# Loading the first attention units' query and key stacks earlier, around the expert phase, and starting the first score pass before the expert outputs are drained

A Trainium2 kernel in raw Bass, reviewed for correctness before it was run.

## The reference

~~~python
import numpy as np
import jax
import jax.numpy as jnp
def _softmax(x, axis=-1):
    return jax.nn.softmax(x, axis=axis)
def _gelu(x):
    return jax.nn.gelu(x, approximate=True)
def _silu(x):
    return jax.nn.silu(x)
def _sigmoid(x):
    return jax.nn.sigmoid(x)
def _layernorm(x, axis=-1, eps=1e-05):
    m = jnp.mean(x, axis=axis, keepdims=True)
    v = jnp.var(x, axis=axis, keepdims=True)
    return (x - m) / jnp.sqrt(v + eps)
def _scatter_add(tgt, idx, src, axis=0):
    return tgt.at[idx].add(src)
def _segment_sum(src, seg, n):
    return jax.ops.segment_sum(src, seg, n)
kernel_name = 'mk_recurrent_d1_jaxref_r4_e8a0e9'
def setup_inputs(seed: int=0):
    np.random.seed(seed)
    _w = jnp.asarray
    def _L0_attn_setup():
        import jax, jax.numpy as jnp
        import numpy as np
        N_HEAD = 16
        WINDOW = 128
        CAUSAL = False
        def _window_attention(x, w_in, b_in, w_out, b_out):
            B, T, D = x.shape
            H = N_HEAD
            hd = D // H
            scale = 1.0 / jnp.sqrt(jnp.float32(hd))
            qkv = jnp.einsum('btd,ed->bte', x, w_in) + b_in
            q, k, v = jnp.split(qkv, 3, axis=-1)
            q = q.reshape(B, T, H, hd).transpose(0, 2, 1, 3)
            k = k.reshape(B, T, H, hd).transpose(0, 2, 1, 3)
            v = v.reshape(B, T, H, hd).transpose(0, 2, 1, 3)
            scores = jnp.einsum('bhqd,bhkd->bhqk', q, k) * scale
            idx = jnp.arange(T)
            diff = idx[:, None] - idx[None, :]
            if CAUSAL:
                allowed = (diff >= 0) & (diff <= WINDOW)
            else:
                allowed = jnp.abs(diff) <= WINDOW
            NEG = jnp.float32(-1e+30)
            scores = jnp.where(allowed[None, None, :, :], scores, NEG)
            attn = jax.nn.softmax(scores, axis=-1)
            ctx = jnp.einsum('bhqk,bhkd->bhqd', attn, v)
            ctx = ctx.transpose(0, 2, 1, 3).reshape(B, T, D)
            out = jnp.einsum('btd,ed->bte', ctx, w_out) + b_out
            return x + out
        key = jax.random.key(seed)
        ks = jax.random.split(key, 5)
        B, T, D = (1, 1024, 256)
        x = jax.random.normal(ks[0], (B, T, D), dtype=jnp.float32)
        w_in = jax.random.normal(ks[1], (3 * D, D), dtype=jnp.float32) * 0.02
        b_in = jax.random.normal(ks[2], (3 * D,), dtype=jnp.float32) * 0.02
        w_out = jax.random.normal(ks[3], (D, D), dtype=jnp.float32) * 0.02
        b_out = jax.random.normal(ks[4], (D,), dtype=jnp.float32) * 0.02
        return {'x': x, 'w_in': w_in, 'b_in': b_in, 'w_out': w_out, 'b_out': b_out}
    _L0_attn_in = _L0_attn_setup()
    def _L0_ffn_setup():
        import jax, jax.numpy as jnp
        import numpy as np
        B, S, H, I, E = (2, 1024, 256, 128, 8)
        key = jax.random.key(seed)
        ks = jax.random.split(key, 5)
        scale_h = 1.0 / np.sqrt(H)
        scale_i = 1.0 / np.sqrt(I)
        return {'hidden_states': jax.random.normal(ks[0], (B, S, H), dtype=jnp.float32), 'gate_w': jax.random.normal(ks[1], (E, H), dtype=jnp.float32) * scale_h, 'w_gate': jax.random.normal(ks[2], (E, I, H), dtype=jnp.float32) * scale_h, 'w_up': jax.random.normal(ks[3], (E, I, H), dtype=jnp.float32) * scale_h, 'w_down': jax.random.normal(ks[4], (E, H, I), dtype=jnp.float32) * scale_i}
    _L0_ffn_in = _L0_ffn_setup()
    _d = {'L0_attn_x': _L0_attn_in['x'], 'L0_attn_w_in': _L0_attn_in['w_in'], 'L0_attn_b_in': _L0_attn_in['b_in'], 'L0_attn_w_out': _L0_attn_in['w_out'], 'L0_attn_b_out': _L0_attn_in['b_out'], 'L0_ffn_gate_w': _L0_ffn_in['gate_w'], 'L0_ffn_w_gate': _L0_ffn_in['w_gate'], 'L0_ffn_w_up': _L0_ffn_in['w_up'], 'L0_ffn_w_down': _L0_ffn_in['w_down']}
    _x0 = _d['L0_attn_x']
    _d['L0_attn_x'] = jax.random.normal(jax.random.fold_in(jax.random.key(seed), 1), (16, 512, 256), dtype=_x0.dtype)
    del _x0
    return _d
def reference(L0_attn_x, L0_attn_w_in, L0_attn_b_in, L0_attn_w_out, L0_attn_b_out, L0_ffn_gate_w, L0_ffn_w_gate, L0_ffn_w_up, L0_ffn_w_down):
    def _L0_attn_ref(x, w_in, b_in, w_out, b_out):
        import jax, jax.numpy as jnp
        import numpy as np
        N_HEAD = 16
        WINDOW = 128
        CAUSAL = False
        def _window_attention(x, w_in, b_in, w_out, b_out):
            B, T, D = x.shape
            H = N_HEAD
            hd = D // H
            scale = 1.0 / jnp.sqrt(jnp.float32(hd))
            qkv = jnp.einsum('btd,ed->bte', x, w_in) + b_in
            q, k, v = jnp.split(qkv, 3, axis=-1)
            q = q.reshape(B, T, H, hd).transpose(0, 2, 1, 3)
            k = k.reshape(B, T, H, hd).transpose(0, 2, 1, 3)
            v = v.reshape(B, T, H, hd).transpose(0, 2, 1, 3)
            scores = jnp.einsum('bhqd,bhkd->bhqk', q, k) * scale
            idx = jnp.arange(T)
            diff = idx[:, None] - idx[None, :]
            if CAUSAL:
                allowed = (diff >= 0) & (diff <= WINDOW)
            else:
                allowed = jnp.abs(diff) <= WINDOW
            NEG = jnp.float32(-1e+30)
            scores = jnp.where(allowed[None, None, :, :], scores, NEG)
            attn = jax.nn.softmax(scores, axis=-1)
            ctx = jnp.einsum('bhqk,bhkd->bhqd', attn, v)
            ctx = ctx.transpose(0, 2, 1, 3).reshape(B, T, D)
            out = jnp.einsum('btd,ed->bte', ctx, w_out) + b_out
            return x + out
        return _window_attention(x, w_in, b_in, w_out, b_out)
    def _L0_ffn_ref(hidden_states, gate_w, w_gate, w_up, w_down):
        import jax, jax.numpy as jnp
        import numpy as np
        B, S, H, I, E = (2, 1024, 256, 128, 8)
        b, s, h = hidden_states.shape
        x = hidden_states.reshape(-1, h)
        logits = x @ gate_w.T
        top_v = jnp.max(logits, axis=-1)
        sel = jnp.argmax(logits, axis=-1)
        rw = jax.nn.sigmoid(top_v)
        out = jnp.zeros_like(x)
        n_exp = gate_w.shape[0]
        for e in range(n_exp):
            mask = (sel == e).astype(x.dtype)
            xs = x * (rw * mask)[:, None]
            g = xs @ w_gate[e].T
            u = xs @ w_up[e].T
            out = out + u * jax.nn.silu(g) @ w_down[e].T
        return out.reshape(b, s, h)
    x = L0_attn_x
    xn = _layernorm(x, axis=-1)
    s = _L0_attn_ref(xn, L0_attn_w_in, L0_attn_b_in, L0_attn_w_out, L0_attn_b_out)
    g = _silu(_L0_ffn_ref(xn, L0_ffn_gate_w, L0_ffn_w_gate, L0_ffn_w_up, L0_ffn_w_down))
    x = x + s * g
    return x
_drawn_inputs = setup_inputs
def setup_inputs(seed=0):
    import zlib
    import numpy as np
    out = dict(_drawn_inputs(seed))
    spreads = {}
    factors = {'L0_attn_w_in': 8.0, 'L0_attn_b_in': 8.0, 'L0_attn_w_out': 8.0, 'L0_attn_b_out': 8.0}
    for name, (base, spread) in spreads.items():
        noise = np.random.default_rng([zlib.crc32(name.encode()), seed]).standard_normal(out[name].shape)
        drawn = base * np.exp(spread * noise) if base else spread * noise
        out[name] = jnp.asarray(drawn.astype(out[name].dtype))
    for name, factor in factors.items():
        out[name] = (out[name] * factor).astype(out[name].dtype)
    return out
~~~

## The kernel before

This version passed the check below.

Parts that the change does not touch are left out, as marked.

~~~python
from contextlib import ExitStack
import concourse.bass as bass
from concourse import mybir
ALU = mybir.AluOpType
ACT = mybir.ActivationFunctionType
F32 = mybir.dt.float32
F32R = mybir.dt.float32r
BF16 = mybir.dt.bfloat16
I32 = mybir.dt.int32
U32 = mybir.dt.uint32
AX_X = mybir.AxisListType.X
P = 128
NEG = -1e30
EPS = 1e-5
PRODUCTS = ((0, 0), (0, 1), (1, 0))
def build(nc, x, w_qkv_t, b_in, w_out_t, b_out, gate_t, w_gate_t, w_up_t, w_down_t, out):
    SEQS, T, D = x.shape
    E, _, I = w_gate_t.shape
    HEADS = 16
    HD = D // HEADS
    N = SEQS * T
    TILES = N // P
    QT = T // P
    DC = D // P
    UNIT_HEADS = HEADS // 2
    PAIRS = UNIT_HEADS // 2
    SCALE = 1.0 / HD ** 0.5
    FT = TILES + E
    FG = FT // 4
    ROWS = FT * P
# ... lines 31 to 33 left out
    xn_dram = nc.dram_tensor("xn_scratch", [SEQS, P, QT, D], F32).ap()
    sorted_dram = nc.dram_tensor("sorted_scratch", [ROWS, D], F32).ap()
    y_dram = nc.dram_tensor("expert_out_scratch", [ROWS, D], F32).ap()
    parts_dram = nc.dram_tensor("parts_scratch", [2, 6, P, T], F32).ap()
    with ExitStack() as ctx:
        def sb(name, shape, dt=F32):
            return ctx.enter_context(nc.sbuf_tensor(name, shape, dt))
# ... lines 41 to 69 left out
        pad_position = sb("pad_position", [P, E], I32)
        experts_word = sb("experts_word", [P, FG], I32)
        pos4 = sb("pos4", [P, 2, 4], I32)
        x_in = sb("x_in", [P, 2, QT, D])
# ... lines 74 to 82 left out
        parts = sb("parts", [P, 4, T])
        q_stack = [sb(f"q_stack{c}", [P, UNIT_HEADS, T], F32R) for c in range(2)]
        k_stack = [w_gu[:, 0, c * PAIRS * T:(c + 1) * PAIRS * T].rearrange("p (a t) -> p a t", t=T) for c in range(2)]
        KEY_ROWS = slice(0, 6 * HD)
        MAX_ROWS = slice(6 * HD, 6 * HD + 2)
        v_stage = scores_and_values[:].rearrange("p a n -> p (a n)").rearrange("p (t h d) -> p t h d", t=QT, d=HD)
        x_next = sb("x_next", [P, QT, D])
        v_aug = [sb(f"v_aug{c}", [P, QT, UNIT_HEADS, 32]) for c in range(2)]
        neg_max = sb("neg_max", [P, 2, QT, 4])
        max_parts = sb("max_parts", [P, QT, 4, 2])
        max_t = sb("max_t", [8, T])
        probs = stage[:, 0:16 * 3 * P].rearrange("p (r h q) -> p r h q", r=4, h=4)
        raw = sb("raw", [P, 4, T])
        recip = sb("recip", [P, HEADS])
        ctx_n = sb("ctx_n", [P, QT, HEADS, HD])
        s_sum = sb("s_sum", [P, D])
        gated = x_in[:, 1]
        y_in = xn[:, 1]
        logits_t = parts
        zero_rows = ctx_n[:, 0].rearrange("p h d -> p (h d)")
        xs = [xn[:, b] for b in range(2)]
        y_out = [x_in[:, b] for b in range(2)]
        tanh_g, act_g, hid = (parts[:, n].rearrange("p (t i) -> p t i", t=4) for n in range(3))
        hid_t = sb("hid_t", [P, 2, 4 * P], F32R)
        ctx_t = hid_t[:, :, 0:DC * P].rearrange("p a (c t) -> p a c t", c=DC)
        tanh_y = raw[:, 0:2].rearrange("p a n -> p (a n)").rearrange("p (t d) -> p t d", t=4)
        ps = ctx.enter_context(nc.psum_tensor("ps", [P, 8, T], F32))
        names = """small_loaded weights_loaded weights_split consts_pool x_loaded0 x_loaded1 bn_done stats_done sd_done
            rstd_done xn_done xn_stored0 xn_stored1 rows_turned rows_hi rows_lo logits_done logits_copied logits_turned logits_kept routed route_link
            tanh_done onehot_ready counts_done positions_ready xn_again0 xn_again1 scaled padded pos_copied scattered0
            scattered1 experts_in0 experts_in1 experts_turned experts_hi experts_lo gu_done tanh_g_done act_g_done hid_done hid_turned
            hid_hi hid_lo y_done tanh_y_done y_ready y_stored0 y_stored1 next_loaded next_turned next_hi next_lo proj_done
            parts_hi parts_lo parts_written v_done v_staged v_copied stack_ready0 stack_ready1 s_done s_maxed max_hi
            max_lo max_turned max_evacuated m_ready0 m_ready1 st_done ex_done masked pv_done raw_done
            raw_turned recip_done ctx_done ctx_turned ctx_hi ctx_lo o_done sum_done gated_done residual_loaded
            residual_ready y_gathered out_ready out_stored ones_ready waits_passed""".split()
        sem = {name: ctx.enter_context(nc.semaphore(name)) for name in names}
        def carried(eng):
            eng.sem_inc(sem["waits_passed"], 1)
        def later(i, n):
            return not isinstance(i, int) or i >= n
        def product(dst, lhs, rhs, chunks, mm):
            todo = [(c, a, b) for c in range(chunks) for a, b in PRODUCTS]
            for n, (c, a, b) in enumerate(todo):
                last = mm(dst, lhs(a, c), rhs(b, c), start=(n == 0), stop=(n == len(todo) - 1))
            return last
        class Step:
            def __init__(self, i, c):
                inner = not isinstance(i, int)
                u = 2 * i + c
                self.u = u
                self.project = inner or 0 <= i <= SEQS - 2
                self.load_next = c == 0 and (inner or i <= SEQS - 3)
                self.turn = c == 1 and (inner or i <= SEQS - 3)
                self.maxima = inner or -1 <= u <= 2 * SEQS - 2
                self.maxima_end = inner or 0 <= u <= 2 * SEQS - 1
                self.probs = inner or 0 <= u <= 2 * SEQS - 1
                self.probs_end = inner or 1 <= u <= 2 * SEQS
                self.output = inner or 1 <= i <= SEQS
        OUTPUT_JOBS = [
            {1: ("turn", 0), 2: ("turn", 1), 3: ("turn", 2), 4: ("turn", 3), 5: ("back", 0), 6: ("out", 0), 7: ("back", 1)},
            {0: ("out", 1), 1: ("back", 2), 2: ("out", 2), 3: ("back", 3), 4: ("out", 3)},
        ]
        none = (None, None)
        def attention(eng, step):
            for i in (-1, 0, 1):
# ... lines 149 to 159 left out
        def store_parts(eng, c):
            for n in range(3):
                eng.dma_start(parts_dram[c, 2 * n:2 * n + 2].rearrange("b r t -> r b t"), parts[:, n:n + 2]).then_inc(
                    sem["parts_written"], 16)
        block = ctx.enter_context(nc.Block())
        @block.sync
        def _(sp):
# ... lines 167 to 175 left out
            def load_rows(i, b, first=False):
                if not first:
                    sp.wait_ge(sem["xn_done"], i - 1)
                    carried(sp)
                sp.dma_start(x_in[:, b], x_g[i]).then_inc(sem[f"x_loaded{b}"], 16)
            def store_rows(i, b):
                sp.wait_ge(sem["xn_done"], i + 1)
                carried(sp)
                sp.dma_start(xn_dram[i], xn[:, b]).then_inc(sem[f"xn_stored{b}"], 16)
            load_rows(1, 1, first=True)
# ... lines 186 to 190 left out
            store_rows(SEQS - 2, 0)
            store_rows(SEQS - 1, 1)
            sp.wait_ge(sem["weights_split"], 3)
            gu = stage[:, 0:E * DC * 2 * I].rearrange("p (e c g i) -> p g c e i", e=E, c=DC, g=2)
            for g, w in enumerate((w_gate_t, w_up_t)):
                for c in range(DC):
                    sp.dma_start(gu[:, g, c], w[:, c * P:(c + 1) * P, :].rearrange("e p i -> p e i")).then_inc(
                        sem["weights_loaded"], 16)
            dn = stage[:, E * DC * 2 * I:].rearrange("p (e n) -> p e n", e=E)
            sp.dma_start(dn, w_down_t.rearrange("e i n -> i e n")).then_inc(sem["weights_loaded"], 16)
            sp.wait_ge(sem["xn_stored0"], 8 * SEQS)
            sp.wait_ge(sem["xn_stored1"], 8 * SEQS)
            sp.wait_ge(sem["rows_turned"], SEQS)
            sp.dma_start(xn[:, 0], xn_dram[0]).then_inc(sem["xn_again0"], 16)
            sp.dma_start(xn[:, 1], xn_dram[1]).then_inc(sem["xn_again1"], 16)
            sp.dma_start(x_next[:], xn_dram[0]).then_inc(sem["next_loaded"], 16)
            with sp.Fori(1, SEQS // 2) as pair:
                for b in range(2):
                    sp.wait_ge(sem["scaled"], 2 * pair + b - 1)
                    carried(sp)
                    sp.dma_start(xn[:, b], xn_dram[2 * pair + b]).then_inc(sem[f"xn_again{b}"], 16)
            sp.wait_ge(sem["scattered0"], 8 * TILES)
            sp.wait_ge(sem["scattered1"], 8 * TILES)
            sp.wait_ge(sem["padded"], 16 * E)
            xs_dram = sorted_dram.rearrange("(k t p) d -> k p t d", p=P, t=4)
            ys_dram = y_dram.rearrange("(k t p) d -> k p t d", p=P, t=4)
            def experts_load(k, b, first=False):
                if not first:
                    sp.wait_ge(sem["experts_turned"], k - 1)
                    carried(sp)
                sp.dma_start(xs[b], xs_dram[k]).then_inc(sem[f"experts_in{b}"], 16)
            def experts_store(k, b):
                sp.wait_ge(sem["y_ready"], k + 1)
                carried(sp)
                sp.dma_start(ys_dram[k], y_out[b]).then_inc(sem[f"y_stored{b}"], 16)
            experts_load(0, 0, first=True)
            experts_load(1, 1, first=True)
            for k in range(2, 5):
                experts_load(k, k % 2)
            with sp.Fori(0, FG // 2 - 3) as pair:
                for b in range(2):
                    experts_store(2 * pair + b, b)
                    experts_load(2 * pair + b + 5, 1 - b)
            experts_store(FG - 6, 0)
            experts_load(FG - 1, 1)
            for k in range(FG - 5, FG):
                experts_store(k, k % 2)
            def store_maxima(u, g, c):
                sp.wait_ge(sem["max_evacuated"], 2 * u + g + 1)
                carried(sp)
                for h in range(4):
                    stacked = PAIRS * (h % 2) + 2 * g + h // 2
                    sp.dma_start(q_stack[c][MAX_ROWS, stacked, :].bitcast(F32), max_t[2 * h:2 * h + 2, :]).then_inc(
                        sem[f"m_ready{g}"], 16)
            def load_stack(u, g, c):
                src = parts_dram[c].rearrange("b (j d p) t -> j b d (p t)", j=2, d=HD)[:, :, :, 2 * g * T:2 * (g + 1) * T]
                for j in range(2):
                    rows, h = slice(3 * HD * j, 3 * HD * (j + 1)), PAIRS * j + 2 * g
                    for n, dst in enumerate((q_stack[c][rows, h:h + 2, :], k_stack[c][rows, 2 * g:2 * g + 2, :])):
                        sp.dma_start(dst.rearrange("r p t -> r (p t)").bitcast(F32), src[j][3 * n:3 * n + 3]).then_inc(
                            sem[f"stack_ready{g}"], 16)
            sp.wait_ge(sem["parts_written"], 96)
            load_stack(0, 0, 0)
            load_stack(0, 1, 0)
            def step(i, c, has):
                u = has.u
                if has.load_next:
                    sp.wait_ge(sem["next_turned"], 2 * (i + 2))
                    carried(sp)
                    sp.dma_start(x_next[:], xn_dram[i + 2]).then_inc(sem["next_loaded"], 16)
                if isinstance(i, int) and i == -1 and c == 0:
                    for g in range(2):
                        sp.wait_ge(sem[f"stack_ready{g}"], 64)
                        load_stack(1, g, 1)
                if has.maxima_end:
                    store_maxima(u, 1, c)
                if has.project:
                    sp.wait_ge(sem["parts_lo"], 2 * (u + 2) + 2)
                    carried(sp)
                    store_parts(sp, c)
                    sp.wait_ge(sem["parts_written"], 48 * (u + 3))
                    carried(sp)
                    sp.wait_ge(sem["st_done"], 32 * u + 16)
                    carried(sp)
                    sp.wait_ge(sem["stack_ready0"], 64 * (u + 2))
                    carried(sp)
                    load_stack(u + 2, 0, c)
                if has.maxima:
                    store_maxima(u + 1, 0, 1 - c)
                if has.project:
                    sp.wait_ge(sem["st_done"], 32 * u + 32)
                    carried(sp)
                    sp.wait_ge(sem["stack_ready1"], 64 * (u + 2))
                    carried(sp)
                    load_stack(u + 2, 1, c)
                if c == 1 and has.output:
                    sp.wait_ge(sem["out_ready"], 4 * i)
                    carried(sp)
                    sp.dma_start(out_g[i - 1], gated).then_inc(sem["out_stored"], 16)
                if c == 1 and has.probs:
                    if isinstance(i, int) and i == 0:
                        sp.wait_ge(sem["y_stored0"], 8 * FG)
                        sp.wait_ge(sem["y_stored1"], 8 * FG)
                    sp.dma_start(xn[:, 0], xn_dram[i]).then_inc(sem["residual_loaded"], 16)
                    sp.dma_start(x_in[:, 0], x_g[i]).then_inc(sem["residual_loaded"], 16)
            attention(sp, step)
            sp.wait_ge(sem["out_stored"], 16 * SEQS)
        @block.gpsimd
        def _(pool):
            g = nc.gpsimd
            g.memset(ident[:], 0.0)
            g.memset(upper_b[:], 1.0)
            g.memset(mask[:], 0.0)
            g.memset(ones_b[:], 1.0)
            for c in range(2):
                g.memset(q_stack[c][:].bitcast(F32), 0.0)
            g.memset(eps_t[:], EPS).then_inc(sem["consts_pool"], 1)
            pool.wait_ge(sem["consts_pool"], 1)
# ... lines 309 to 324 left out
            for n in range(E):
                g.indirect_dma_start(out=sorted_dram[:, :], out_offset=rows_at(pad_position[:, n:n + 1]),
                                     in_=zero_rows, in_offset=None).then_inc(sem["padded"], 16)
            def scatter(i, b, first=False):
                if not first:
                    pool.wait_ge(sem[f"scattered{b}"], 32 * (i - b))
                    carried(pool)
                g.tensor_copy(pos4[:, b], position[:, bass.ds(i * 4, 4)]).then_inc(sem["pos_copied"], 1)
                pool.wait_ge(sem["pos_copied"], i + 1)
# ... lines 334 to 336 left out
                for t in range(4):
                    g.indirect_dma_start(out=sorted_dram[:, :], out_offset=rows_at(pos4[:, b, t:t + 1]),
                                         in_=x_in[:, b, t, :], in_offset=None).then_inc(sem[f"scattered{b}"], 16)
            scatter(0, 0, first=True)
            scatter(1, 1, first=True)
            with pool.Fori(1, SEQS // 2) as pair:
                scatter(2 * pair, 0)
                scatter(2 * pair + 1, 1)
            pool.wait_ge(sem["gu_done"], FG)
            for c in range(2):
                last = g.memset(k_stack[c][P - 32:P].bitcast(F32), 1.0)
            last.then_inc(sem["ones_ready"], 1)
            pool.wait_ge(sem["ones_ready"], 1)
            pool.wait_ge(sem["small_loaded"], 96)
            pool.wait_ge(sem["y_stored0"], 8 * FG)
            pool.wait_ge(sem["y_stored1"], 8 * FG)
            def step(i, c, has):
                u = has.u
                for n in range(8):
# ... lines 356 to 386 left out
                    if kind == "out" and has.output:
                        pool.wait_ge(sem["gated_done"], 4 * (i - 1) + t + 1)
                        carried(pool)
                        g.tensor_tensor(gated[:, t], gated[:, t], x_in[:, 0, t], ALU.add).then_inc(sem["out_ready"], 1)
                    if c == 1 and n >= 6 and has.probs:
                        if n == 6:
                            if later(i, 1):
                                pool.wait_ge(sem["y_gathered"], 64 * i)
                                carried(pool)
                            g.tensor_copy(pos4[:, 0], position[:, bass.ds(i * 4, 4)]).then_inc(sem["pos_copied"], 1)
# ... lines 397 to 401 left out
                        for t in (0, 1) if n == 6 else (2, 3):
                            g.indirect_dma_start(out=y_in[:, t, :], out_offset=None, in_=y_dram[:, :],
                                                 in_offset=rows_at(pos4[:, 0, t:t + 1])).then_inc(sem["y_gathered"], 16)
            attention(pool, step)
        @block.scalar
        def _(act):
# ... lines 408 to 446 left out
            def part_hi(w, c, n, first=False):
                act.wait_ge(sem["proj_done"], 2 * w + n + 1)
                if n == 0 and not first:
                    act.wait_ge(sem["parts_written"], 48 * w)
                col = 2 * n + c
                a.activation(parts[:, 1 + n].bitcast(F32R), ps[:, 7, :], ACT.Identity,
# ... lines 453 to 456 left out
            for w in range(2):
# ... lines 458 to 460 left out
                store_parts(act, w)
            act.wait_ge(sem["parts_written"], 96)
            def two_banks(b):
                return ps[:, b:b + 2, :].rearrange("p b (t n) -> p (b t) n", t=2)
            def experts_hi(k, b, first=False):
                act.wait_ge(sem["experts_turned"], k + 1)
                if not first:
                    act.wait_ge(sem["gu_done"], k - 1)
                a.activation(xt[b][:, 0], ps[:, 0:2, :], ACT.Copy).then_inc(sem["experts_hi"], 1)
            def gate_tanh(k, first=False):
                act.wait_ge(sem["gu_done"], k + 1)
                if not first:
                    act.wait_ge(sem["hid_done"], k)
                a.activation(tanh_g, two_banks(2)[:, :, 0:I], ACT.Tanh, scale=0.5).then_inc(sem["tanh_g_done"], 1)
            def hid_hi(k, first=False):
# ... lines 476 to 479 left out
            def result_tanh(k, first=False):
                act.wait_ge(sem["y_done"], k + 1)
                if not first:
                    act.wait_ge(sem["y_ready"], k)
                a.activation(tanh_y, two_banks(5), ACT.Tanh, scale=0.5).then_inc(sem["tanh_y_done"], 1)
            experts_hi(0, 0, first=True)
# ... lines 486 to 541 left out
        def _(dve):
# ... lines 543 to 550 left out
            for c in range(2):
                v.memset(v_aug[c][:], 1.0)
            def split(dst, src):
                link(v.tensor_copy(dst(0), src))
                return v.tensor_tensor(dst(1), src, dst(0).bitcast(F32), ALU.subtract)
            dve.wait_ge(sem["weights_loaded"], 48)
            split(lambda h: w_gl[:, h], stage_gate).then_inc(sem["weights_split"], 1)
            split(lambda h: w_qkv[:, h], stage_qkv).then_inc(sem["weights_split"], 1)
            split(lambda h: w_o[:, h], stage_o).then_inc(sem["weights_split"], 1)
            def statistics(i, b):
                dve.wait_ge(sem[f"x_loaded{b}"], 8 * (i - b) + 16)
# ... lines 562 to 678 left out
            dve.wait_ge(sem["weights_loaded"], 16 * 8)
            split(lambda h: w_gu[:, h], stage[:, 0:E * DC * 2 * I]).then_inc(sem["weights_split"], 1)
            split(lambda h: w_dn[:, h], stage[:, E * DC * 2 * I:]).then_inc(sem["weights_split"], 1)
            def next_lo(job, ch):
                dve.wait_ge(sem["next_hi"], job + 1)
# ... lines 684 to 727 left out
            def gate(k, first=False):
# ... lines 729 to 734 left out
                v.scalar_tensor_tensor(out=hid, in0=act_g, scalar=0.5, in1=two_banks(2)[:, :, I:2 * I], op0=ALU.mult,
                                       op1=ALU.mult).then_inc(sem["hid_done"], 1)
            def result(k, b, first=False):
                dve.wait_ge(sem["tanh_y_done"], k + 1)
                if not first:
                    dve.wait_ge(sem[f"y_stored{b}"], 8 * (k - b))
                v.scalar_tensor_tensor(out=y_out[b], in0=tanh_y, scalar=1.0, in1=two_banks(5), op0=ALU.add,
                                       op1=ALU.mult).then_inc(sem["y_ready"], 1)
            experts_lo(0, 0)
            experts_lo(1, 1)
# ... lines 745 to 765 left out
            def step(i, c, has):
# ... lines 767 to 776 left out
                def evacuate_maxima(w, g):
                    m = 2 * w + g
                    dve.wait_ge(sem["max_turned"], m + 1)
                    if not isinstance(m, int) or m > 0:
                        dve.wait_ge(sem[f"m_ready{1 - g}"], 64 * (w + g))
                    v.tensor_copy(max_t[:], ps[0:8, 7, :]).then_inc(sem["max_evacuated"], 1)
                def row_max(n):
                    head, tile = n // 4, n % 4
# ... lines 785 to 788 left out
                    v.tensor_tensor_reduce(out=ps[:, n % 3, 0:span * P], in0=ps[:, n % 3, 0:span * P],
                                           in1=mask[:, first:first + span].rearrange("p b k -> p (b k)"),
                                           scale=-1.0, scalar=-NEG, op0=ALU.add, op1=ALU.min,
                                           accum_out=neg_max[:, head // 4, tile, head % 4:head % 4 + 1]).then_inc(
                        sem["s_maxed"], 1)
                for n in range(8):
# ... lines 795 to 818 left out
                    if kind == "turn" and has.output:
                        view = ps[:, 3, :].rearrange("p (h d) -> p h d", d=32)
                        dve.wait_ge(sem["raw_turned"], done + 1)
                        v.reciprocal(recip[:], view[:, :, HD]).then_inc(sem["recip_done"], 1)
                        dve.wait_ge(sem["recip_done"], done + 1)
                        if t == 0 and later(i, 2):
                            dve.wait_ge(sem["ctx_turned"], done)
                        v.tensor_tensor(ctx_n[:, t], view[:, :, 0:HD],
                                        recip[:].unsqueeze(2).to_broadcast([P, HEADS, HD]), ALU.mult).then_inc(
                            sem["ctx_done"], 1)
                    if kind == "back" and has.output:
                        dve.wait_ge(sem["ctx_hi"], done + 1)
                        v.tensor_tensor(ctx_t[:, 1], ps[:, 3, 0:DC * P].rearrange("p (c t) -> p c t", c=DC),
                                        ctx_t[:, 0].bitcast(F32), ALU.subtract).then_inc(sem["ctx_lo"], 1)
                    if kind == "out" and has.output:
                        dve.wait_ge(sem["o_done"], done + 1)
                        dve.wait_ge(sem["residual_ready"], done + 1)
                        v.tensor_tensor(s_sum[:], ps[:, 3, 0:D], xn[:, 0, t], ALU.add).then_inc(sem["sum_done"], 1)
                        dve.wait_ge(sem["sum_done"], done + 1)
                        if t == 0:
                            dve.wait_ge(sem["y_gathered"], 64 * i)
                            if later(i, 2):
                                dve.wait_ge(sem["out_stored"], 16 * (i - 1))
                        v.scalar_tensor_tensor(out=gated[:, t], in0=y_in[:, t], scalar=0.5, in1=s_sum[:], op0=ALU.mult,
                                               op1=ALU.mult).then_inc(sem["gated_done"], 1)
            attention(dve, step)
        @block.tensor
        def _(pe):
# ... lines 847 to 941 left out
            def front_products(k, b, first=False):
                e = experts_of(k)
                pe.wait_ge(sem["experts_lo"], k + 1)
                if not first:
                    pe.wait_ge(sem["hid_done"], k)
                for t in range(4):
                    last = product(ps[:, 2 + t // 2, (t % 2) * 2 * I:(t % 2 + 1) * 2 * I],
                                   lambda a, c: xt[b][:, a, c, t * P:(t + 1) * P],
                                   lambda a, c: w_gu[:, a, bass.ds(e[t] * (DC * 2 * I) + c * 2 * I, 2 * I)], DC, mm)
                last.then_inc(sem["gu_done"], 1)
            def back_turn(k, first=False):
                pe.wait_ge(sem["hid_done"], k + 1)
                if not first:
                    pe.wait_ge(sem["hid_lo"], k)
# ... lines 956 to 958 left out
            def back_products(k, first=False):
                e = experts_of(k)
                pe.wait_ge(sem["hid_lo"], k + 1)
                if not first:
                    pe.wait_ge(sem["y_ready"], k)
                for t in range(4):
                    last = product(ps[:, 5 + t // 2, (t % 2) * D:(t % 2 + 1) * D],
# ... lines 966 to 968 left out
            front_turn(0, 0, first=True)
            front_turn(1, 1)
            front_products(0, 0, first=True)
            front_turn(2, 0)
            back_turn(0, first=True)
            front_products(1, 1)
            back_products(0, first=True)
            front_turn(3, 1)
            back_turn(1)
            with pe.Fori(1, FG // 2 - 1) as pair:
                for b in range(2):
                    k = 2 * pair + b
                    front_products(k, b)
                    back_products(k - 1)
                    front_turn(k + 2, b)
                    back_turn(k)
            for b, k in enumerate((FG - 2, FG - 1)):
                front_products(k, b)
                back_products(k - 1)
                back_turn(k)
            back_products(FG - 1)
            pe.wait_ge(sem["y_ready"], FG)
            def step(i, c, has):
                u = has.u
                def turn_maxima(w, g):
                    pe.wait_ge(sem["max_lo"], 2 * w + g + 1)
                    for t in range(QT):
                        last = tr(ps[0:8, 7, t * P:(t + 1) * P], max_parts[:, t].rearrange("p h l -> p (h l)"), ident[:])
                    last.then_inc(sem["max_turned"], 1)
                def spare_job(n):
                    if has.project and n == 0:
                        if c == 0:
                            pe.wait_ge(sem["next_lo"], 2 * (i + 2))
                        else:
                            pe.wait_ge(sem["v_staged"], 2 * (i + 2))
                        project(u + 2, c, 0)
                    if has.maxima_end and n == 1:
                        if has.project:
                            pe.wait_ge(sem["parts_lo"], 2 * (u + 2) + 1)
                        else:
                            pe.wait_ge(sem["max_evacuated"], 2 * u + 1)
                        turn_maxima(u, 1)
                    if has.project and n == 2:
                        if has.maxima_end:
                            pe.wait_ge(sem["max_evacuated"], 2 * u + 2)
                        else:
                            pe.wait_ge(sem["parts_lo"], 2 * (u + 2) + 1)
                        project(u + 2, c, 1)
# ... lines 1017 to 1022 left out
                    if has.maxima and n == 4:
# ... lines 1024 to 1027 left out
                        elif has.project:
                            pe.wait_ge(sem["parts_lo"], 2 * (u + 2) + 2)
                        else:
                            pe.wait_ge(sem["max_evacuated"], 2 * u + 2)
                        turn_maxima(u + 1, 0)
                    if has.project and c == 0 and n == 5:
                        if has.maxima:
                            pe.wait_ge(sem["max_evacuated"], 2 * (u + 1) + 1)
                        else:
                            pe.wait_ge(sem["v_staged"], 2 * (i + 1) + 1)
                        project_values(i + 1, 1)
                    if has.turn and n == 5:
                        pe.wait_ge(sem["max_evacuated"], 2 * (u + 1) + 1)
                        turn_next(2 * (i + 2) + 1, 1)
                def output_job(n):
                    kind, t = OUTPUT_JOBS[c].get(n, none)
                    if not kind or not has.output:
                        return
                    done = 4 * (i - 1) + t
                    if kind == "turn":
                        if t == 0:
                            pe.wait_ge(sem["raw_done"], 4 * i)
                            if later(i, 2):
                                pe.wait_ge(sem["sum_done"], done)
                        else:
                            pe.wait_ge(sem["ctx_done"], done)
                        for g in range(4):
                            last = tr(ps[:, 3, g * P:(g + 1) * P], raw[:, g, t * P:(t + 1) * P], ident[:])
                        last.then_inc(sem["raw_turned"], 1)
                    elif kind == "back":
                        if t == 0:
                            pe.wait_ge(sem["ctx_done"], 4 * i)
                        else:
                            pe.wait_ge(sem["sum_done"], done)
                        flat = ctx_n[:, t].rearrange("p h d -> p (h d)")
                        for ch in range(DC):
                            last = tr(ps[:, 3, ch * P:(ch + 1) * P], flat[:, ch * P:(ch + 1) * P], ident[:])
                        last.then_inc(sem["ctx_turned"], 1)
                    else:
                        pe.wait_ge(sem["ctx_lo"], done + 1)
                        product(ps[:, 3, 0:D], lambda a, ch: ctx_t[:, a, ch, :], lambda a, ch: w_o[:, a, ch, :], DC,
                                mm).then_inc(sem["o_done"], 1)
                def scores_t(n, h):
                    g, item = n // 4, n % 4
                    lo, span = key_span(item)
                    pair, j = 2 * g + h // 2, h % 2
                    e = 4 * n + h
                    if item == 0 and h == 0:
                        pe.wait_ge(sem[f"m_ready{g}"], 64 * (u + 1))
                    if not isinstance(i, int) or 32 * u + e >= 2:
                        pe.wait_ge(sem["ex_done"], 32 * u + e - 1)
                    mm(ps[:, 4 + e % 2, 0:span * P], k_stack[c][0:MAX_ROWS.stop, pair, item * P:(item + 1) * P],
                       q_stack[c][0:MAX_ROWS.stop, PAIRS * j + pair, lo * P:(lo + span) * P], start=True,
                       stop=True).then_inc(sem["st_done"], 1)
                def scores(n):
                    head, tile = n // 4, n % 4
                    pair, j = head // 2, head % 2
                    lo, span = key_span(tile)
                    if n % 16 == 0:
                        pe.wait_ge(sem[f"stack_ready{head // 4}"], 64 * (u + 2))
                    if not isinstance(i, int) or 32 * (u + 1) + n >= 3:
                        pe.wait_ge(sem["s_maxed"], 32 * (u + 1) + (n - 2 if n >= 2 else n - 1))
                    mm(ps[:, n % 3, 0:span * P], q_stack[1 - c][KEY_ROWS, PAIRS * j + pair, tile * P:(tile + 1) * P],
                       k_stack[1 - c][KEY_ROWS, pair, lo * P:(lo + span) * P], start=True, stop=True).then_inc(
                        sem["s_done"], 1)
                def context(w, half, n):
                    g, item = n // 4, n % 4
                    lo, span = key_span(item)
                    pe.wait_ge(sem["masked"], 8 * w + n + 1)
                    if item == 0:
                        if not isinstance(i, int) or 2 * w + g > 0:
                            pe.wait_ge(sem["raw_done"], 2 * w + g)
                        if g == 0:
                            pe.wait_ge(sem["v_copied"], w + 1)
                    for h in range(4):
                        last = mm(ps[32 * h:32 * h + 32, 6, lo * P:(lo + span) * P], v_aug[half][:, item, 4 * g + h, :],
                                  probs[:, item, h, 0:span * P], start=(item == 0), stop=(item == QT - 1),
                                  tile_position=(0, 32 * h), skip_group_check=True)
                    last.then_inc(sem["pv_done"], 1)
                def score_items(n, h):
                    if has.probs:
                        scores_t(n, h)
                    if has.maxima:
                        scores(4 * n + h)
                for n in range(8):
                    score_items(n, 0)
                    score_items(n, 1)
                    spare_job(n)
                    score_items(n, 2)
                    score_items(n, 3)
                    if n == 0 and has.probs_end:
                        context(u - 1, 1 - c, 7)
                    elif n > 0 and has.probs:
                        context(u, c, n - 1)
                    output_job(n)
            pe.wait_ge(sem["ones_ready"], 1)
            attention(pe, step)
def kernel(**inputs):
    import numpy as np
    import concourse.bacc as bacc
    from concourse.bass_utils import run_bass_kernel_spmd
    get = {k: np.asarray(v) for k, v in inputs.items()}
    def by_unit(a):
        qk, v = a[:512], a[512:]
        qk = qk.reshape((2, 2, 4, 2, 16) + a.shape[1:])
        qk = np.moveaxis(qk, 2, 4).reshape((512,) + a.shape[1:])
# ... lines 1134 to 1147 left out
    args = [nc.dram_tensor(k, list(a.shape), mybir.dt.from_np(a.dtype), kind="ExternalInput").ap()
            for k, a in arrays.items()]
    shape = list(arrays["x"].shape)
    args.append(nc.dram_tensor("out", shape, F32, kind="ExternalOutput").ap())
# ... lines 1152 to 1155 left out
~~~

## The change

The change shortens the hand-over from the expert phase to attention. The query rows of units 0 and 1 live in tensors of their own, so they are fetched as soon as the projected parts are in DRAM, counted on a new semaphore `first_queries_ready`. The key rows share memory with `w_gu`, so unit 0's are fetched once the last gate/up product is done, ahead of the last two expert stores. TensorE may then start unit 0's maximum scores after `hid_done`, and the wait for `y_ready` moves to the first step that writes the PSUM banks of the expert output.

~~~diff
--- before.py
+++ after.py
@@ -114,9 +114,9 @@
             hid_hi hid_lo y_done tanh_y_done y_ready y_stored0 y_stored1 next_loaded next_turned next_hi next_lo proj_done
             parts_hi parts_lo parts_written v_done v_staged v_copied stack_ready0 stack_ready1 s_done s_maxed max_hi
             max_lo max_turned max_evacuated m_ready0 m_ready1 st_done ex_done masked pv_done raw_done
             raw_turned recip_done ctx_done ctx_turned ctx_hi ctx_lo o_done sum_done gated_done residual_loaded
-            residual_ready y_gathered out_ready out_stored ones_ready waits_passed""".split()
+            residual_ready y_gathered out_ready out_stored ones_ready first_queries_ready waits_passed""".split()
         sem = {name: ctx.enter_context(nc.semaphore(name)) for name in names}
         def carried(eng):
             eng.sem_inc(sem["waits_passed"], 1)
         def later(i, n):
@@ -208,8 +208,26 @@
                 for b in range(2):
                     sp.wait_ge(sem["scaled"], 2 * pair + b - 1)
                     carried(sp)
                     sp.dma_start(xn[:, b], xn_dram[2 * pair + b]).then_inc(sem[f"xn_again{b}"], 16)
+            def store_maxima(u, g, c):
+                sp.wait_ge(sem["max_evacuated"], 2 * u + g + 1)
+                carried(sp)
+                for h in range(4):
+                    stacked = PAIRS * (h % 2) + 2 * g + h // 2
+                    sp.dma_start(q_stack[c][MAX_ROWS, stacked, :].bitcast(F32), max_t[2 * h:2 * h + 2, :]).then_inc(
+                        sem[f"m_ready{g}"], 16)
+            def load_stack(g, c, n, done=None):
+                src = parts_dram[c].rearrange("b (j d p) t -> j b d (p t)", j=2, d=HD)[:, :, :, 2 * g * T:2 * (g + 1) * T]
+                for j in range(2):
+                    rows, h = slice(3 * HD * j, 3 * HD * (j + 1)), PAIRS * j + 2 * g
+                    dst = k_stack[c][rows, 2 * g:2 * g + 2, :] if n else q_stack[c][rows, h:h + 2, :]
+                    sp.dma_start(dst.rearrange("r p t -> r (p t)").bitcast(F32), src[j][3 * n:3 * n + 3]).then_inc(
+                        done or sem[f"stack_ready{g}"], 16)
+            sp.wait_ge(sem["parts_written"], 96)
+            for c in range(2):
+                for g in range(2):
+                    load_stack(g, c, 0, sem["first_queries_ready"])
             sp.wait_ge(sem["scattered0"], 8 * TILES)
             sp.wait_ge(sem["scattered1"], 8 * TILES)
             sp.wait_ge(sem["padded"], 16 * E)
             xs_dram = sorted_dram.rearrange("(k t p) d -> k p t d", p=P, t=4)
@@ -232,37 +250,25 @@
                     experts_store(2 * pair + b, b)
                     experts_load(2 * pair + b + 5, 1 - b)
             experts_store(FG - 6, 0)
             experts_load(FG - 1, 1)
-            for k in range(FG - 5, FG):
+            for k in range(FG - 5, FG - 2):
                 experts_store(k, k % 2)
-            def store_maxima(u, g, c):
-                sp.wait_ge(sem["max_evacuated"], 2 * u + g + 1)
-                carried(sp)
-                for h in range(4):
-                    stacked = PAIRS * (h % 2) + 2 * g + h // 2
-                    sp.dma_start(q_stack[c][MAX_ROWS, stacked, :].bitcast(F32), max_t[2 * h:2 * h + 2, :]).then_inc(
-                        sem[f"m_ready{g}"], 16)
-            def load_stack(u, g, c):
-                src = parts_dram[c].rearrange("b (j d p) t -> j b d (p t)", j=2, d=HD)[:, :, :, 2 * g * T:2 * (g + 1) * T]
-                for j in range(2):
-                    rows, h = slice(3 * HD * j, 3 * HD * (j + 1)), PAIRS * j + 2 * g
-                    for n, dst in enumerate((q_stack[c][rows, h:h + 2, :], k_stack[c][rows, 2 * g:2 * g + 2, :])):
-                        sp.dma_start(dst.rearrange("r p t -> r (p t)").bitcast(F32), src[j][3 * n:3 * n + 3]).then_inc(
-                            sem[f"stack_ready{g}"], 16)
-            sp.wait_ge(sem["parts_written"], 96)
-            load_stack(0, 0, 0)
-            load_stack(0, 1, 0)
+            sp.wait_ge(sem["gu_done"], FG)
+            load_stack(0, 0, 1)
+            load_stack(1, 0, 1)
+            experts_store(FG - 2, 0)
+            experts_store(FG - 1, 1)
             def step(i, c, has):
                 u = has.u
                 if has.load_next:
                     sp.wait_ge(sem["next_turned"], 2 * (i + 2))
                     carried(sp)
                     sp.dma_start(x_next[:], xn_dram[i + 2]).then_inc(sem["next_loaded"], 16)
                 if isinstance(i, int) and i == -1 and c == 0:
                     for g in range(2):
-                        sp.wait_ge(sem[f"stack_ready{g}"], 64)
-                        load_stack(1, g, 1)
+                        sp.wait_ge(sem[f"stack_ready{g}"], 32)
+                        load_stack(g, 1, 1)
                 if has.maxima_end:
                     store_maxima(u, 1, c)
                 if has.project:
                     sp.wait_ge(sem["parts_lo"], 2 * (u + 2) + 2)
@@ -271,19 +277,21 @@
                     sp.wait_ge(sem["parts_written"], 48 * (u + 3))
                     carried(sp)
                     sp.wait_ge(sem["st_done"], 32 * u + 16)
                     carried(sp)
-                    sp.wait_ge(sem["stack_ready0"], 64 * (u + 2))
+                    sp.wait_ge(sem["stack_ready0"], 64 * (u + 1))
                     carried(sp)
-                    load_stack(u + 2, 0, c)
+                    load_stack(0, c, 0)
+                    load_stack(0, c, 1)
                 if has.maxima:
                     store_maxima(u + 1, 0, 1 - c)
                 if has.project:
                     sp.wait_ge(sem["st_done"], 32 * u + 32)
                     carried(sp)
-                    sp.wait_ge(sem["stack_ready1"], 64 * (u + 2))
+                    sp.wait_ge(sem["stack_ready1"], 64 * (u + 1))
                     carried(sp)
-                    load_stack(u + 2, 1, c)
+                    load_stack(1, c, 0)
+                    load_stack(1, c, 1)
                 if c == 1 and has.output:
                     sp.wait_ge(sem["out_ready"], 4 * i)
                     carried(sp)
                     sp.dma_start(out_g[i - 1], gated).then_inc(sem["out_stored"], 16)
@@ -986,9 +994,9 @@
                 front_products(k, b)
                 back_products(k - 1)
                 back_turn(k)
             back_products(FG - 1)
-            pe.wait_ge(sem["y_ready"], FG)
+            pe.wait_ge(sem["hid_done"], FG)
             def step(i, c, has):
                 u = has.u
                 def turn_maxima(w, g):
                     pe.wait_ge(sem["max_lo"], 2 * w + g + 1)
@@ -1083,9 +1091,13 @@
                     head, tile = n // 4, n % 4
                     pair, j = head // 2, head % 2
                     lo, span = key_span(tile)
                     if n % 16 == 0:
-                        pe.wait_ge(sem[f"stack_ready{head // 4}"], 64 * (u + 2))
+                        if isinstance(u, int) and u == -1:
+                            pe.wait_ge(sem["first_queries_ready"], 128)
+                            pe.wait_ge(sem[f"stack_ready{head // 4}"], 32)
+                        else:
+                            pe.wait_ge(sem[f"stack_ready{head // 4}"], 64 * (u + 1))
                     if not isinstance(i, int) or 32 * (u + 1) + n >= 3:
                         pe.wait_ge(sem["s_maxed"], 32 * (u + 1) + (n - 2 if n >= 2 else n - 1))
                     mm(ps[:, n % 3, 0:span * P], q_stack[1 - c][KEY_ROWS, PAIRS * j + pair, tile * P:(tile + 1) * P],
                        k_stack[1 - c][KEY_ROWS, pair, lo * P:(lo + span) * P], start=True, stop=True).then_inc(
@@ -1108,8 +1120,10 @@
                     if has.probs:
                         scores_t(n, h)
                     if has.maxima:
                         scores(4 * n + h)
+                if isinstance(i, int) and i == 0 and c == 0:
+                    pe.wait_ge(sem["y_ready"], FG)
                 for n in range(8):
                     score_items(n, 0)
                     score_items(n, 1)
                     spare_job(n)
~~~

## The check

The check is the build for the chip, then a run in the instruction-level simulator with its race detector on. The run must end, and the outputs must be finite and agree with the reference within bounds. The ways it can end:

A. it passes
B. a data race: two accesses to the same memory (SBUF, PSUM or DRAM) that nothing orders, a PSUM bank conflict among them
C. a semaphore race: a wait that different increments can meet, or an increment or clear that is not ordered with a wait and can change what the wait sees
D. deadlock or hang: instructions wait on each other for ever, whether the build finds the cycle, the simulator stops, or the run times out
E. NaN or inf turns up in an output or on the way
F. wrong values: finite, but they differ from the reference by more than the check allows
G. a read of memory that was never written or still holds another tile's data, or an access out of bounds
H. the build refuses the kernel: no space, an operand or instruction that the hardware rules do not allow, or a check of the builder such as low-precision accumulation
I. the chip stops the program with an error

## The review, before the run

Sizes used below: SEQS=16, TILES=64, FT=72, FG=18. `load_stack` now issues two DMAs (+32) per call.

**stack_ready counts.**
- Unit 0 adds 32 (keys only) and unit 1 adds 32. Every later unit adds 64 per g, so after unit w≥1 the total is 64·w.
- PE asks 32 at u=-1, and otherwise `64 * (u + 1)` for unit u+1. The last is u=30: 64·31, and the supply is 64+30·64, which is equal.
- SP asks 32 before unit 1's keys and `64 * (u + 1)` before loading unit u+2. Each increment batch is issued only after the previous total was waited for, so no threshold can be met by a mixture.

**first_queries_ready.** Four calls of two DMAs give 128, and PE waits for exactly 128. Units 0 and 1 are both covered, because unit 1 is read later in PE order.

**q_stack written early.**
- It is its own `sb` tensor, and none of the aliases listed after it use it.
- The pool memset precedes the `consts_pool` increment. SP reaches the load through `rows_turned` and `parts_written`, which rest on the constants through transposes and normalisation.
- The reload for unit 2 waits `st_done`. PE raises that only after passing the 128 wait, so the WAW is ordered.

**parts_dram.**
- All six initial stores must land (6·16=96) before the query loads.
- SP never waits on `first_queries_ready`, so the rewrite by `store_parts(sp, 0)` at u=0 deserves a look. `store_maxima` first waits `max_evacuated`. That follows DVE's evacuation, PE's `turn_maxima`, and the PE scores behind the 128 wait. The rewrite is ordered transitively, and `carried(sp)` follows the wait.

**k_stack over w_gu.**
- `sp.wait_ge(sem["gu_done"], FG)` covers every front product.
- Pool's ones go to partitions 96–127 and the loads to 0–95. k_stack 0 and 1 occupy different columns.

**Deadlock.**
- SP now waits `parts_written` before the first `experts_load`. ACT stores both parts before `experts_hi(0, 0, first=True)`, and the initial projections must precede `front_turn(0, 0, first=True)`. Nothing there needs expert input.
- Loads 0–17 and stores 0–15 are all issued before the `gu_done` wait.
- `result(17)` needs `y_stored1` ≥ 8·16=128, met by stores 1..15. `result(16)` needs `y_stored0` ≥ 128, met by 0..14. Neither needs the delayed stores 16 and 17.

**PSUM.**
- At i=-1 the flags leave only `scores` (banks 0–2) and the spare jobs. The visible spare code and its waits place those on bank 7.
- Banks 0–1 were released by `experts_lo`=18, and banks 2–3 by `hid_done`=18. The last `back_products` already waits `hid_lo`=18.
- Banks 5–6 may still be read by ACT and DVE. They are first rewritten by `scores_t` and `context`, which need `has.probs`. PE waits `y_ready`=18 at i=0, c=0, before any of them. `attention` passes -1, 0 and 1 as plain integers, so the branch is taken.
- The Trainium skill's PSUM page treats collisions per bank and quadrant, so work in different banks is safe.

**Other SBUF aliases.** `raw`, `parts`, `gated` and `y_in` are first rewritten at i≥0 under existing waits. Pool still waits for both `y_stored` totals.

**Indices.** `n` selects queries (0) or keys (1), matching the former `enumerate`, and `src[j][3*n:3*n+3]` is unchanged. All calls match the new (g, c, n) order. No arithmetic changes.

**Least trust.** Two constant waits on SP (`parts_written`, `gu_done`) each cover several DMAs without `carried`. If a wait protected only the next DMA, the later ones would race. The earlier code already relied on this pattern: `experts_load(1, 1, first=True)` comes second after the uncarried `scattered` waits, and that version passed. Hidden code waiting on `stack_ready` with old counts would hang, but its consumers appear to be PE and SP only.

A 0.87, B 0.06, C 0.02, D 0.02, E 0.003, F 0.01, G 0.007, H 0.008, I 0.002

Forecast: A.

## The result

The version passed the check.

## An earlier try

An earlier version of this change failed with a semaphore race:

~~~text
SemaphoreRace: SP (I-250) increments semaphore 161:stack_ready0 from 96 to 112 and is not ordered after PE (I-6452)'s wait for it >= 96, which can be met by SP (I-152) (incremented it to 16), SP (I-153) (incremented it to 32), SP (I-156) (incremented it to 48), SP (I-157) (incremented it to 64), SP (I-237) (incremented it to 80), SP (I-238) (incremented it to 96) and also by SP (I-153) (incremented it to 32), SP (I-156) (incremented it to 48), SP (I-157) (incremented it to 64), SP (I-237) (incremented it to 80), SP (I-238) (incremented it to 96) and this update: on hardware the wait may pass after either.
~~~

From that version to this one:

~~~diff
--- before.py
+++ after.py
@@ -109,19 +109,19 @@
         ps = ctx.enter_context(nc.psum_tensor("ps", [P, 8, T], F32))
         names = """small_loaded weights_loaded weights_split consts_pool x_loaded0 x_loaded1 bn_done stats_done sd_done
             rstd_done xn_done xn_stored0 xn_stored1 rows_turned rows_hi rows_lo logits_done logits_copied logits_turned logits_kept routed route_link
             tanh_done onehot_ready counts_done positions_ready xn_again0 xn_again1 scaled padded pos_copied scattered0
             scattered1 experts_in0 experts_in1 experts_turned experts_hi experts_lo gu_done tanh_g_done act_g_done hid_done hid_turned
             hid_hi hid_lo y_done tanh_y_done y_ready y_stored0 y_stored1 next_loaded next_turned next_hi next_lo proj_done
             parts_hi parts_lo parts_written v_done v_staged v_copied stack_ready0 stack_ready1 s_done s_maxed max_hi
             max_lo max_turned max_evacuated m_ready0 m_ready1 st_done ex_done masked pv_done raw_done
             raw_turned recip_done ctx_done ctx_turned ctx_hi ctx_lo o_done sum_done gated_done residual_loaded
-            residual_ready y_gathered out_ready out_stored ones_ready waits_passed""".split()
+            residual_ready y_gathered out_ready out_stored ones_ready first_queries_ready waits_passed""".split()
         sem = {name: ctx.enter_context(nc.semaphore(name)) for name in names}
         def carried(eng):
             eng.sem_inc(sem["waits_passed"], 1)
         def later(i, n):
             return not isinstance(i, int) or i >= n
         def product(dst, lhs, rhs, chunks, mm):
             todo = [(c, a, b) for c in range(chunks) for a, b in PRODUCTS]
             for n, (c, a, b) in enumerate(todo):
                 last = mm(dst, lhs(a, c), rhs(b, c), start=(n == 0), stop=(n == len(todo) - 1))
@@ -210,29 +210,29 @@
                     carried(sp)
                     sp.dma_start(xn[:, b], xn_dram[2 * pair + b]).then_inc(sem[f"xn_again{b}"], 16)
             def store_maxima(u, g, c):
                 sp.wait_ge(sem["max_evacuated"], 2 * u + g + 1)
                 carried(sp)
                 for h in range(4):
                     stacked = PAIRS * (h % 2) + 2 * g + h // 2
                     sp.dma_start(q_stack[c][MAX_ROWS, stacked, :].bitcast(F32), max_t[2 * h:2 * h + 2, :]).then_inc(
                         sem[f"m_ready{g}"], 16)
-            def load_stack(g, c, n):
+            def load_stack(g, c, n, done=None):
                 src = parts_dram[c].rearrange("b (j d p) t -> j b d (p t)", j=2, d=HD)[:, :, :, 2 * g * T:2 * (g + 1) * T]
                 for j in range(2):
                     rows, h = slice(3 * HD * j, 3 * HD * (j + 1)), PAIRS * j + 2 * g
                     dst = k_stack[c][rows, 2 * g:2 * g + 2, :] if n else q_stack[c][rows, h:h + 2, :]
                     sp.dma_start(dst.rearrange("r p t -> r (p t)").bitcast(F32), src[j][3 * n:3 * n + 3]).then_inc(
-                        sem[f"stack_ready{g}"], 16)
+                        done or sem[f"stack_ready{g}"], 16)
             sp.wait_ge(sem["parts_written"], 96)
             for c in range(2):
                 for g in range(2):
-                    load_stack(g, c, 0)
+                    load_stack(g, c, 0, sem["first_queries_ready"])
             sp.wait_ge(sem["scattered0"], 8 * TILES)
             sp.wait_ge(sem["scattered1"], 8 * TILES)
             sp.wait_ge(sem["padded"], 16 * E)
             xs_dram = sorted_dram.rearrange("(k t p) d -> k p t d", p=P, t=4)
             ys_dram = y_dram.rearrange("(k t p) d -> k p t d", p=P, t=4)
             def experts_load(k, b, first=False):
                 if not first:
                     sp.wait_ge(sem["experts_turned"], k - 1)
                     carried(sp)
@@ -260,39 +260,40 @@
             experts_store(FG - 1, 1)
             def step(i, c, has):
                 u = has.u
                 if has.load_next:
                     sp.wait_ge(sem["next_turned"], 2 * (i + 2))
                     carried(sp)
                     sp.dma_start(x_next[:], xn_dram[i + 2]).then_inc(sem["next_loaded"], 16)
                 if isinstance(i, int) and i == -1 and c == 0:
                     for g in range(2):
+                        sp.wait_ge(sem[f"stack_ready{g}"], 32)
                         load_stack(g, 1, 1)
                 if has.maxima_end:
                     store_maxima(u, 1, c)
                 if has.project:
                     sp.wait_ge(sem["parts_lo"], 2 * (u + 2) + 2)
                     carried(sp)
                     store_parts(sp, c)
                     sp.wait_ge(sem["parts_written"], 48 * (u + 3))
                     carried(sp)
                     sp.wait_ge(sem["st_done"], 32 * u + 16)
                     carried(sp)
-                    sp.wait_ge(sem["stack_ready0"], 64 * (u + 2))
+                    sp.wait_ge(sem["stack_ready0"], 64 * (u + 1))
                     carried(sp)
                     load_stack(0, c, 0)
                     load_stack(0, c, 1)
                 if has.maxima:
                     store_maxima(u + 1, 0, 1 - c)
                 if has.project:
                     sp.wait_ge(sem["st_done"], 32 * u + 32)
                     carried(sp)
-                    sp.wait_ge(sem["stack_ready1"], 64 * (u + 2))
+                    sp.wait_ge(sem["stack_ready1"], 64 * (u + 1))
                     carried(sp)
                     load_stack(1, c, 0)
                     load_stack(1, c, 1)
                 if c == 1 and has.output:
                     sp.wait_ge(sem["out_ready"], 4 * i)
                     carried(sp)
                     sp.dma_start(out_g[i - 1], gated).then_inc(sem["out_stored"], 16)
                 if c == 1 and has.probs:
                     if isinstance(i, int) and i == 0:
@@ -1085,20 +1086,23 @@
                         pe.wait_ge(sem["ex_done"], 32 * u + e - 1)
                     mm(ps[:, 4 + e % 2, 0:span * P], k_stack[c][0:MAX_ROWS.stop, pair, item * P:(item + 1) * P],
                        q_stack[c][0:MAX_ROWS.stop, PAIRS * j + pair, lo * P:(lo + span) * P], start=True,
                        stop=True).then_inc(sem["st_done"], 1)
                 def scores(n):
                     head, tile = n // 4, n % 4
                     pair, j = head // 2, head % 2
                     lo, span = key_span(tile)
                     if n % 16 == 0:
-                        first_unit = isinstance(u, int) and u == -1
-                        pe.wait_ge(sem[f"stack_ready{head // 4}"], 96 if first_unit else 64 * (u + 2))
+                        if isinstance(u, int) and u == -1:
+                            pe.wait_ge(sem["first_queries_ready"], 128)
+                            pe.wait_ge(sem[f"stack_ready{head // 4}"], 32)
+                        else:
+                            pe.wait_ge(sem[f"stack_ready{head // 4}"], 64 * (u + 1))
                     if not isinstance(i, int) or 32 * (u + 1) + n >= 3:
                         pe.wait_ge(sem["s_maxed"], 32 * (u + 1) + (n - 2 if n >= 2 else n - 1))
                     mm(ps[:, n % 3, 0:span * P], q_stack[1 - c][KEY_ROWS, PAIRS * j + pair, tile * P:(tile + 1) * P],
                        k_stack[1 - c][KEY_ROWS, pair, lo * P:(lo + span) * P], start=True, stop=True).then_inc(
                         sem["s_done"], 1)
                 def context(w, half, n):
                     g, item = n // 4, n % 4
                     lo, span = key_span(item)
                     pe.wait_ge(sem["masked"], 8 * w + n + 1)
~~~

## Which parts matter

Each of these was run through the same check:

- the change without its part at lines 212 to 254 (from `sp.wait_ge(sem["scattered0"], 8 * TILES)`) of the kernel before: failed with a semaphore race ("SemaphoreRace: SP (I-246) waits for semaphore $161 stack_ready0 >= 32, which can be met by SP (I-234) (incremented it to 16), SP (I-235) (incremented it to 32) and also by SP (I-236) (incremented it to 48), SP (I-237) (incremented it to 64): on hardware the wait may pass after either.")
- the change without its part at lines 275 to 285 (from `sp.wait_ge(sem["stack_ready0"], 64 * (u + 2))`) of the kernel before: was refused by the build ("IndexError: slice (Some(2048), Some(3072), None) for dimension 3 is out of range [0, 2048] for [2, 6, 16, 2048] /   line 302, in _: attention(sp, step) /   line 150, in attention: step(i, c, Step(i, c))")
- the change without its part at lines 1087 to 1112 (from `pe.wait_ge(sem[f"stack_ready{head // 4}"], 64 * (u + 2))`) of the kernel before: deadlocked ("DeadlockException: Deadlock detected! / simulate(): machine quiescent with 6 timeline(s) still parked — deadlock: /   core 0 I-1589: parked on SemWait { wait: SyncWait { sync_type: semaphore, id: 171, ant_name: Some("st_done"), wait_mode: sem_ge_imm, wait_value: Some(2), wait_reg: None }, receive_overhead_ns: 8 }")

## Why

**Mixed counts on `stack_ready`.** The earlier try and one of the omitted parts failed with a semaphore race here. A call to `load_stack` now starts two DMAs, 32 in all.
- Unit 0's queries and unit 1's queries count on `first_queries_ready` (4 calls, 8 DMAs, 128). Only unit 0's keys put the first 32 on each `stack_ready{g}`.
- SP passes `sp.wait_ge(sem[f"stack_ready{g}"], 32)` before it starts unit 1's keys. PE's wait for 32 can therefore be met only by unit 0's two key DMAs.

The earlier try decides this. There the queries of units 0 and 1 raised `stack_ready0` to 64 and unit 0's keys to 96, and PE waited for 96. SP then started another increment, 96 to 112, without waiting. The tool lists a second way to reach 96, in which the first increment (I-152) is missing and the late one stands in for it.

The run without lines 212 to 254 shows the same fault on the SP side. Four increments were outstanding under a wait for 32, so either pair could meet it.

**The lower totals.** Unit w≥1 leaves 64·w on each semaphore, so PE asks `64 * (u + 1)` for unit u+1 and SP asks the same before loading unit u+2.

The run without lines 1087 to 1112 kept `64 * (u + 2)` on PE:
- At u=0, PE runs `scores_t(0, 0)`, which raises `st_done` to 1. It then enters `scores(0)` and waits for `stack_ready0` ≥ 128, with 64 supplied.
- The next supply is SP's `load_stack(0, c, 0)`, placed after `sp.wait_ge(sem["st_done"], 32 * u + 16)`.
- PE, the waiter, thus stands after one score and before the fifteen others that SP, the holder, needs. The printed `st_done` wait for 2 fits a count stopped at 1.

**The new argument order.** The run without lines 275 to 285 still called `load_stack(u + 2, 0, c)`. Under the new signature, u=0 makes g=2, and 2·2·512 = 2048, the start of the refused slice. This shows that calls and signature must change together. It does not test the new SP thresholds.

**Query and key memory.**
- The 96 of `parts_written` covers all six part stores before the query loads.
- The key loads write over `w_gu`, and `sp.wait_ge(sem["gu_done"], FG)` puts them after the last front product.
- `parts_dram` is rewritten only after `store_maxima` has waited for unit 0's evacuated maxima, which rest on PE having passed the 128 wait. SP's wait on `parts_lo` appears to order it too, since it rests on PE's projections at u=0, which come later in PE's order than the 128 wait. Without any such order, a rewrite could overtake a query load (not run).

**PSUM.** `pe.wait_ge(sem["hid_done"], FG)` lets PE into step i=-1, which writes banks 0–2 and, in `turn_maxima`, bank 7 (the body of `turn_next` is not printed). Expert results may still be read from banks 5–6. `scores_t` writes banks 4 and 5, and `context` writes bank 6. Both come after `pe.wait_ge(sem["y_ready"], FG)` at i=0, c=0.

**Expert stores.** Stores 0 to 15 precede the `gu_done` wait. `result(16)` needs `y_stored0` ≥ 128, met by the eight even stores 0 to 14, and `result(17)` needs `y_stored1` ≥ 128, met by the eight odd stores 1 to 15. Delaying stores 16 and 17 therefore closes no cycle.

**Not settled.** The moved `y_ready` wait was left out only together with the PE counts. That run stopped before `scores_t` reached bank 5, so it does not show that the wait is needed. Nor does any run isolate the `gu_done` wait. Whether the earlier try could have kept one semaphore, with an SP wait for 96 before the next increment, is not run. Some of the spare jobs and of the scalar and vector code are not printed; there the argument rests on the pass.

## On a chip

The Trainium skill's DMA page says that engines finish a DMA's parts independently and that two DMAs sharing a semaphore can fill each other's count. The code's waits for whole totals (32, 128, 64 per unit), with no further increment started before the previous total, are meant for that. No chip run is shown, and neither is whether the earlier loads save time there.

## The review in hindsight

The forecast was right. The deciding step was the count of `stack_ready`: 32 for unit 0, 32 for unit 1, then 64 for each later unit. With it stood the sentence "Each increment batch is issued only after the previous total was waited for, so no threshold can be met by a mixture." That is the property the earlier try lacked, and the review checked it on both the SP and the PE side.

The ranking can be questioned. "Least trust" went to the constant waits without `carried`, a pattern the passing version already used. The shown failures with a semaphore race or a deadlock all came from the `stack_ready` batches and their thresholds, which were closed in three bullets. The remark about "Hidden code waiting on `stack_ready` with old counts would hang" came near: one omitted part kept the old PE count, and that run did deadlock.

The PSUM argument on banks 5–6 was sound from the visible lines, but no run isolates it.

## What to carry to other kernels

When DMAs that counted together are split so that some start earlier, list every increment of the semaphore in order. Ask of each wait whether a later increment could replace an earlier one that has not landed. Giving the early batch its own semaphore takes it out of the mixture; for batches that still share a semaphore, check that the issuer waits for the full previous total, or is ordered after the consumer's wait for it, before it starts the next batch. This version does both. Then work out every threshold on every engine again from the new list of increments (here the first fell by 32 and the later ones by 64): the old totals left on a consumer deadlocked here.
